# A change to a kernel

A Trainium2 kernel in raw Bass. Each change is traced through the code before it is run; then its result is given, and at the end why.

## The inputs

From the reference program:

~~~python
kernel_name = 'mk_seq_preln_d2_jaxref_r8_4a1d2a'
~~~

The reference program's inputs, by name, type and shape:

~~~text
L0_attn_hidden_states: float32 [2, 1024, 128]
L0_attn_Wq: float32 [128, 128]
L0_attn_bq: float32 [128]
L0_attn_Wk: float32 [128, 128]
L0_attn_bk: float32 [128]
L0_attn_Wv: float32 [128, 128]
L0_attn_bv: float32 [128]
L0_attn_rel_bias: float32 [32, 16]
L0_ffn_W_r: float32 [128, 128]
L0_ffn_W_k: float32 [128, 128]
L0_ffn_W_v: float32 [128, 128]
L0_ffn_mu_r: float32 [128]
L0_ffn_mu_k: float32 [128]
L1_attn_lmlg: float32 [128]
L1_attn_theta: float32 [128]
L1_attn_last_conv_init: float32 [128]
L1_attn_ln_w: float32 [128]
L1_attn_ln_b: float32 [128]
L1_attn_w1: float32 [128, 512]
L1_attn_b1: float32 [512]
L1_attn_w2: float32 [512, 128]
L1_attn_b2: float32 [128]
L1_ffn_gate_w: float32 [8, 128]
L1_ffn_w1: float32 [8, 352, 128]
L1_ffn_w3: float32 [8, 352, 128]
L1_ffn_w2: float32 [8, 128, 352]
~~~

## The kernel

This version passes the check below. Parts that the changes do not touch are left out, as marked.

~~~python
import concourse.bass as bass
from concourse import mybir
from concourse.alu_op_type import AluOpType as ALU
from contextlib import ExitStack
import numpy as np
F32 = mybir.dt.float32
F32R = mybir.dt.float32r
BF16 = mybir.dt.bfloat16
U32 = mybir.dt.uint32
ACT = mybir.ActivationFunctionType
AX = mybir.AxisListType
B, S, D = 2, 1024, 128
H = 16
DH = D // H
NB = 32
NBLK = S // 128
PAIRS = B * H // 2
BAND = 32
EPS = 1e-5
DIAG, EDGE, STEP, BASED = 0, 256, 416, 544
WCOLS = 800
NPARTS = 416
TERMS = 6
ROW_STEP = 48
ROW_MAX = 51
ROWS = 53
VW = DH + 1
SLOT_TILES = 23
ROUND = float(1.5 * 2 ** 23)
def buckets(n):
    n = np.maximum(n, 0)
    large = 16 + (np.log(np.maximum(n, 1).astype(np.float32) / np.float32(16)) / np.float32(np.log(2.0))
                  * np.float32(16)).astype(np.int32)
    return np.where(n < 16, n, np.minimum(large, NB - 1))
def bias_selectors():
    sel = np.zeros((NB, WCOLS), np.float32)
    for at, distances, base in ((DIAG, range(-127, 128), 0), (EDGE, range(1, 160), NB - 1), (STEP, [BAND] * 128, 0),
                                (BASED, range(-127, 128), NB - 1)):
        for c, n in enumerate(distances):
            sel[buckets(np.array(n)), at + c] += 1
            sel[base, at + c] -= 1
    return sel
def step_rows():
    rows = np.zeros((14, 2 * S), np.float32)
    rows[:3, S:] = 1
    rows[3:5] = 1
    rows[5:13] = np.triu(np.ones((128, 128), np.float32), 1).reshape(8, 2 * S)
    rows[13, :SLOT_TILES] = np.arange(SLOT_TILES)
    rows[13, 32:160] = np.arange(128)
    rows[13, 160:176] = np.tile(np.arange(NBLK), 2)
    rows[13, 176:192] = np.tile(np.arange(NBLK), 2) + np.repeat(np.arange(2) - 64, NBLK)
    return rows
class Pair:
    def __init__(self, turn, r):
        self.turn, self.r = turn, r
        self.set = r % 3
        self.use = r // 3 + turn
    def __add__(self, n):
        return Pair(self.turn, self.r + n)
    @property
    def n(self):
        return self.turn * 3 + self.r
class Chain:
    def __init__(self, eng, sem, base=0):
        self.eng, self.sem, self.base, self.k = eng, sem, base, 0
    def mark(self, ins):
        self.k += 1
        return ins.then_inc(self.sem, 1)
    def settle(self):
        self.eng.wait_ge(self.sem, self.base + self.k)
AHEAD = 6
MAX_AT = 12
RING = 2 * 16 + 1
KB_BUFS = 4
VALUES_AT = {4: ((0, 0),), 5: ((0, 1), (1, 0)), 6: ((1, 1),), 7: ((2, 0),), 8: ((2, 1),), 9: ((3, 0),), 10: ((3, 1),),
             11: ((4, 0),), 12: ((4, 1),), 13: ((5, 0),), 14: ((5, 1),), 15: ((6, 0),)}
VALUES_AFTER = {0: ((6, 1),), 1: ((7, 0),), 2: ((7, 1),)}
MIX_AT = {(14, 12): ("context", 0), (14, 13): ("context", 1), (15, 3): ("turn", 0), (15, 4): ("turn", 1),
          (15, 5): ("keys", 0), (15, 6): ("gate", 0), (15, 7): ("keys", 1), (15, 8): ("values", 0), (15, 9): ("gate", 1),
          (15, 11): ("values", 1)}
GATE_AT = (7, 10)
def ring_slot(j, half):
    return 2 * j + half + (1 if j >= MAX_AT else 0)
def ring_use(slot):
    if slot == 2 * MAX_AT:
        return None
    return divmod(slot - (1 if slot > 2 * MAX_AT else 0), 2)
def context_rows_out(sp, p, CT, CD, ctx_out):
    for a in range(2):
        for half in range(2):
            g = 32 * (2 * a + half)
            sp.dma_start(CD[bass.ds(p.n, 1), a, :, half * 512:half * 512 + 512].rearrange("o c t -> (o c) t"),
                         CT[g:g + VW, p.set, :]).then_inc(ctx_out[p.set], 16)
def context_in(sp, b, XT, XN, CD, ctx_in):
    at = b * (H * VW * S)
    sp.dma_start(XT[:, b * S:b * S + S], bass.AP(CD.tensor, at, [[VW * S, H], [S, DH], [1, S]])).then_inc(ctx_in, 16)
    sp.dma_start(XN[0:H, NBLK * b:NBLK * b + NBLK, :].rearrange("h n d -> h (n d)"),
                 bass.AP(CD.tensor, at + DH * S, [[VW * S, H], [1, S]])).then_inc(ctx_in, 16)
class Kept:
    def __init__(self, nc, ctx):
        def sb(name, shape):
            return ctx.enter_context(nc.sbuf_tensor("kept_" + name, shape, F32))
        self.ROWS = sb("rows", [128, 6, 512])
        self.X2, self.A, self.HH = ([self.ROWS[:, n + c, :].rearrange("p (g d) -> p g d", d=D) for c in range(2)]
                                    for n in (0, 2, 4))
        self.R2W, self.K2W = sb("r_prev", [D, D]), sb("k_prev", [D, D])
        self.MU1, self.B1 = sb("mu1", [128, 2]), sb("b1_sum", [128, 4])
        self.CR, self.CI, self.CI2 = sb("cr", [128, D]), sb("ci", [128, D]), sb("ci2", [128, D])
        self.W1, self.W2, self.W4, self.W5 = (sb(f"work{n}", [128, D]) for n in range(4))
def attention_block(nc, ctx, io, X, XT, XN, CT, CD, ID, later_loads, loaded, bv_added, ctx_out, ctx_in, wt, kept):
    (x, Wq, bq, Wk, bk, Wv, bv, rel, ident_d, flip_d, sel_d, rows_d) = io
    def dram(name, shape, dt=F32):
        return nc.dram_tensor(name, shape, dt, kind="Internal").ap()
    QD, KD = dram("q_parts", (B * D, 3, S), BF16), dram("k_parts", (B * D, 3, S), BF16)
    WD, WPD = dram("bias_vectors", (2 * H, WCOLS - EDGE)), dram("bias_parts", (2 * H, 3, NPARTS), BF16)
    SD = dram("step_rows", (2 * H, 5, S), BF16)
    MD = dram("row_maxima", (PAIRS, 2, 2, S), BF16)
    def sb(name, shape, dt=F32):
        return ctx.enter_context(nc.sbuf_tensor("sb_" + name, shape, dt))
    def pb(name, shape):
        return ctx.enter_context(nc.psum_tensor(name, shape, F32))
    def sem(name):
        return ctx.enter_context(nc.semaphore(name))
    WQ, WK, WV = sb("wq", [D, D]), sb("wk", [D, D]), sb("wv", [D, D])
    BQ, BQS, BK, BV = sb("bq_col", [D, 1]), sb("bq_scaled", [D, 1]), sb("bk_col", [D, 1]), sb("bv_rows", [128, D])
    REL, SEL = sb("rel", [NB, 2 * H]), sb("sel", [NB, WCOLS])
    FLIP, FLIP3, IDB = sb("flip", [128, 128]), sb("flip_3", [96, 128], BF16), sb("ident_b", [128, 128], BF16)
    KRB = sb("key_rows_b", [5, 2 * S], BF16)
    DELTA = sb("far_bias", [128, 2 * H])
    W, WP = sb("bias_w", [2 * H, WCOLS]), sb("bias_w_parts", [2 * H, 3, BASED], BF16)
    STEPS = sb("steps", [2 * H, 5, S], BF16)
    VH = sb("v_by_pair", [128, PAIRS, NBLK, 16])
    QP, KP = (kept.ROWS[:, n:n + 3, :].rearrange("p a t -> p (a t)").bitcast(BF16)
              .rearrange("p (c n t) -> p c n t", c=2, n=3) for n in (0, 3))
    QF, KF = sb("q_full", [128, 2, 512]), sb("k_full", [128, 2, 512])
    ST, MV = sb("ln_stats", [128, 16, 6]), sb("ln_mv", [128, 16, 2])
    VE, RSTD, MHALF = sb("ln_ve", [128, 16]), sb("ln_rstd", [128, 16]), sb("minus_half", [128, 16])
    QO, KO = sb("q_operand", [128, 3, S], BF16), sb("k_operand", [128, 3, 2 * S], BF16)
    TT, TP = sb("bias_tables", [128, 3, 2, 160]), sb("bias_table_parts", [96, 3, 2, 192], BF16)
    VB = sb("v_operand", [128, 3, 2, NBLK, 32])
    P = sb("probs", [128, KB_BUFS, 2, S])
    KR, WR = P[0:5, 3, :, :].rearrange("r c t -> r (c t)"), P[0:2 * H, 2, 0, 0:BASED]
    SC = sb("band_scores", [128, 2, 160])
    MX = sb("max_parts", [128, 3, 2, NBLK, 3])
    M, MHL = sb("row_max", [128, 2, NBLK]), sb("max_high_low", [128, 2, 2, NBLK], BF16)
    MR = sb("max_rows", [32, 128], BF16)
    PA = [pb(f"psA{n}", [128, 512]) for n in range(3)]
    PB = pb("psB", [128, 4 * 512])
    PV = pb("psV", [128, 512])
# ... lines 150 to 161 left out
    LOADS = 2 * (3 + 4 + 1) + 2 + 6
    MXN = [sb(f"m_xn_{c}", [128, 4, D]) for c in range(2)]
    X1 = [XT[:, S + 512 * m:S + 512 * m + 512].rearrange("p (g d) -> p g d", d=D) for m in range(2)]
    XNT = [sb(f"m_xnt_{c}", [128, 513]) for c in range(2)]
    RS, MST, MMV = sb("m_rs", [128, 2, 64]), sb("m_st", [128, 8, 6]), sb("m_mv", [128, 8, 2])
    MVE, MRSTD = sb("m_ve", [128, 2, 2, 4]), sb("m_rstd", [128, 2, 2, 4])
    R1W, K1W, L1W = wt["r"], wt["k"], wt["l1"]
    TURNED, KEYS = (PA[1], PA[2]), (PA[0], PA[2])
    GROUPS = range(4)
    def quarter_of(bank):
        return bank[:].rearrange("p (g d) -> p g d", g=4)
    def keys_of(full, m):
        return full[:, m, :].rearrange("p (g d) -> p g d", g=4)
    def quarter(n):
        return PB[:, 512 * n:512 * n + 512]
    Q_BANKS = (quarter(0), quarter(3), quarter(0), quarter(3))
    K_BANKS = (quarter(1), PA[0][:], quarter(1), quarter(0))
    V_BANKS = (quarter(2), PA[1][:], quarter(2), quarter(1))
    x_v = x.rearrange("b (n p) d -> p (b n) d", p=128)
    def load_keys(eng, p, heads=range(2)):
        for a in heads:
            at = p.n * (16 * 3 * S) + a * DH * 3 * S
            for row, n, part, step in ((0, 3 * DH, 0, S), (24, DH, 0, 3 * S), (32, DH, 1, 3 * S), (40, DH, 0, 3 * S)):
                row += 64 * a
                eng.dma_start(KO[row:row + n, p.set, :].rearrange("d (c t) -> d c t", c=2),
                              bass.AP(KD.tensor, at + part * S, [[step, n], [0, 2], [1, S]])
                              ).then_inc(ops_in[p.set], 16)
    def steady(eng, do_pair):
        do_pair(Pair(0, 0), first=True)
        for n in range(1, 14):
            do_pair(Pair(0, n))
        do_pair(Pair(0, 14), left=1)
        do_pair(Pair(0, 15), left=0)
    def next_tile(p, j, left):
        t = j + AHEAD
        if t < 16:
            return (p + 1, t) if left else (None, None)
        return (p + 2, t - 16) if left == 2 else (None, None)
    def tile_at(t):
        return 1 - t % 2, t // 2
    def score_bank(t, half):
        j = t - AHEAD if t >= AHEAD else t + 16 - AHEAD
        return PA[ring_slot(j, half) % 3]
    block = ctx.enter_context(nc.Block())
    @block.sync
    def _(sp):
# ... lines 208 to 227 left out
        def parts_out(c):
            b, half = c // 2, c % 2
            for dst, src, high, low, out in ((QD, QP, "q_high", f"q_low{b}", q_out), (KD, KP, "k_high", f"k_low{b}", k_out)):
                view = dst[b * D:b * D + D, :, half * 512:half * 512 + 512]
                sp.wait_ge(s[high], c + 1)
                sp.dma_start(view[:, 0:1, :], src[:, c % 2, 0:1, :]).then_inc(out[c], 16)
                sp.wait_ge(s[low], half + 1)
                sp.dma_start(view[:, 1:3, :], src[:, c % 2, 1:3, :]).then_inc(out[c], 16)
        def load_queries(p):
            for a in range(2):
                at = p.n * (16 * 3 * S) + a * DH * 3 * S
                for row, n, view in ((0, 3, [[3 * S, DH], [0, 3], [1, S]]), (24, 2, [[0, 2], [3 * S, DH], [1, S]]),
                                     (40, 1, [[3 * S, DH], [1, S]])):
                    row += 64 * a
                    sp.dma_start(QO[row:row + DH * n, p.set, :], bass.AP(QD.tensor, at + (3 - n) * S, view)
                                 ).then_inc(ops_in[p.set], 16)
        def load_steps(p):
            for a in range(2):
                sp.dma_start(QO[64 * a + ROW_STEP:64 * a + ROWS, p.set, :],
                             SD[bass.ds(p.n * 2 + a, 1)].rearrange("o r t -> (o r) t")).then_inc(ops_in[p.set], 16)
        def load_tables(p):
            for at, seg, n in ((0, BASED - EDGE, 128), (128, 0, 32)):
                sp.dma_start(TT[:, p.set, :, at:at + n], bass.AP(WD.tensor, p.n * (2 * (WCOLS - EDGE)) + seg,
                                                                 [[1, 128], [WCOLS - EDGE, 2], [1, n]])
                             ).then_inc(ops_in[p.set], 16)
            for a in range(2):
                for at, seg, n in ((0, DIAG + 96, 128), (128, DIAG + 96, 32), (160, EDGE, 32)):
                    sp.dma_start(TP[:, p.set, a, at:at + n],
                                 bass.AP(WPD.tensor, (p.n * 2 + a) * (3 * NPARTS) + seg, [[NPARTS, 3], [1, 32], [1, n]])
                                 ).then_inc(ops_in[p.set], 16)
        def maxima(p):
            sp.wait_ge(s["max_rows"], p.n + 1)
            sp.dma_start(MD.rearrange("n a h (t q) -> n (a h t) q", q=128)[bass.ds(p.n, 1)]
                         .rearrange("o r q -> (o r) q"), MR[:]).then_inc(s["max_out"], 16)
            sp.wait_ge(s["max_out"], p.n * 16 + 16)
            for a in range(2):
                sp.dma_start(QO[64 * a + ROW_MAX:64 * a + ROWS, p.set, :],
                             MD[bass.ds(p.n, 1), :, a, :].rearrange("o r t -> (o r) t")).then_inc(s["max_in"], 16)
        def context_out(p):
            sp.wait_ge(s["evac_done"], p.n + 1)
            context_rows_out(sp, p, CT, CD, ctx_out)
# ... lines 269 to 286 left out
        def do_pair(p, first=False, left=2):
# ... lines 288 to 294 left out
            if first:
                parts_out(2)
                parts_out(3)
                for c in range(2, 4):
                    sp.wait_ge(q_out[c], 32)
                    sp.wait_ge(k_out[c], 32)
            else:
                if p.n == 13:
                    for n in range(3):
# ... lines 304 to 310 left out
    def _(pool):
        pool.memset(MHALF[:], -0.5).then_inc(s["half_ready"], 1)
        pool.memset(FLIP3[:], 0.0).then_inc(s["flip_zero"], 1)
        pool.memset(STEPS[:, 3:5, :], 0.0).then_inc(s["steps_ready"], 1)
        pool.memset(VB[:], 0.0).then_inc(s["vb_zero"], 1)
        pool.wait_ge(s["vb_zero"], 1)
        pool.memset(VB[:, :, :, :, DH:DH + 1], 1.0).then_inc(s["vb_zero"], 1)
        pool.wait_ge(s["half_ready"], 1)
        for b in range(B):
            pool.wait_ge(s["x_ve"], b + 1)
            tiles = slice(NBLK * b, NBLK * b + NBLK)
            pool.tensor_tensor(RSTD[:, tiles], VE[:, tiles], MHALF[:, tiles], ALU.pow).then_inc(s["x_rstd"], 1)
        def values(p):
            for a in range(2):
                pool.tensor_copy(VB[:, p.set, a, :, 0:DH],
                                 VH[:, bass.ds(p.n, 1), :, a * DH:a * DH + DH].rearrange("p o n c -> p (o n) c")
                                 ).then_inc(s["vb_ready"], 1)
        pool.wait_ge(s["x_rstd"], 2)
        pool.wait_ge(s["v_read"], 2)
        pool.wait_ge(s["vb_zero"], 2)
        values(Pair(0, 0))
        for c in (2, 3):
            for full, parts, high, rest, mid, low, out in ((QF, QP, "q_high", "q_rest1", "q_mid1", "q_low1", q_out),
                                                           (KF, KP, "k_high", "k_rest1", "k_mid1", "k_low1", k_out)):
                full, (hi, mi, lo) = full[:, c % 2, :], (parts[:, c % 2, n, :] for n in range(3))
                pool.wait_ge(s[high], c + 1)
                pool.wait_ge(out[c % 2], 32)
                pool.tensor_tensor(full, full, hi, ALU.subtract).then_inc(s[rest], 1)
                pool.wait_ge(s[rest], c - 1)
                pool.tensor_copy(mi, full).then_inc(s[mid], 1)
                pool.wait_ge(s[mid], c - 1)
                pool.tensor_tensor(lo, full, mi, ALU.subtract).then_inc(s[low], 1)
        pool.wait_ge(s["flip_in"], 32)
        pool.wait_ge(s["xn_ready"], 16)
        pool.tensor_tensor(X[:], X[:], BV[:].rearrange("p (o d) -> p o d", o=1).to_broadcast([128, 16, D]), ALU.add
                           ).then_inc(bv_added, 1)
        for dst, src in later_loads:
            pool.dma_start(dst, src).then_inc(loaded, 16)
        def do_pair(p, first=False, left=2):
            if left:
                if not first:
                    pool.wait_ge(s["b_ready"], p.n * 16)
                values(p + 1)
        steady(pool, do_pair)
        for m in range(2):
            pool.wait_ge(s["m_ve"], m + 1)
            pool.tensor_tensor(MRSTD[:, m, 0, :], MVE[:, m, 0, :], MHALF[:, 0:4], ALU.pow).then_inc(s["m_rstd"], 1)
        for m in range(2):
            pool.wait_ge(s["m_ve2"], m + 1)
            pool.tensor_tensor(MRSTD[:, m, :, :], MVE[:, m, :, :], MHALF[:, 0:8].rearrange("p (w g) -> p w g", w=2),
                               ALU.pow).then_inc(s["m_rstd2"], 1)
# ... lines 362 to 398 left out
        def max_copy(p):
            act.wait_ge(s["max_psum"], p.n + 1)
            act.wait_ge(s["max_out"], p.n * 16)
            nc.scalar.copy(MR[:], PA[2 * MAX_AT % 3][0:32, 0:128]).then_inc(s["max_rows"], 1)
        def evacuate(p):
            act.wait_ge(s["pv_done"], p.n * NBLK + NBLK)
            act.wait_ge(ctx_out[p.set], p.use * 64 + 64)
            nc.scalar.copy(CT[:, p.set, :], PV[:]).then_inc(s["evac_done"], 1)
# ... lines 407 to 439 left out
    def _(pe):
# ... lines 441 to 446 left out
        def transposes(c):
            pe.wait_ge(s["xn_ready"], 4 * c + 4)
            if c == 0:
                pe.wait_ge(s["w_in"], 16 * 6)
            else:
                pe.wait_ge(s["xt_ready"], c)
            for n in range(4):
                ins = nc.tensor.transpose(PV[:, 128 * n:128 * n + 128], XN[:, 4 * c + n, :], ID[:])
            ins.then_inc(s["xt_psum"], 1)
# ... lines 456 to 477 left out
        def free_bank(turn, slot):
            before, p = slot - 3, turn
            if before < 0:
                before, p = before + RING, turn + -1
            use = ring_use(before)
            if use is None:
                pe.wait_ge(s["max_rows"], p.n + 2)
                return
            used = p.n * 32 + (32 + 2 * (use[0] + AHEAD) + use[1] + 1)
            pe.wait_ge(s["a_used"], used)
        def scores(turn, j, p, t, half, fresh=False):
            a, qb = tile_at(t)
            if t == 0 and half == 0:
                pe.wait_ge(ops_in[p.set], p.use * (16 * LOADS) + 16 * LOADS)
            slot = ring_slot(j, half)
            if not fresh:
                free_bank(turn, slot)
            at = 128 * qb + 128 + 512 * half
            nc.tensor.matmul(PA[slot % 3][:], QO[64 * a:64 * a + ROWS, p.set, 128 * qb:128 * qb + 128],
                             KO[64 * a:64 * a + ROWS, p.set, at:at + 512], start=True, stop=True
                             ).then_inc(s["a_ready"], 1)
        def scores_T(p, j, half, first):
            kb, a = j // 2, j % 2
            if half == 0 and not (first and j < 2):
                pe.wait_ge(s["exp_done"], p.n * 16 + (j - 1))
            lo = half * 512
            c0, c1 = max(lo, 128 * kb), min(lo + 512, 128 * kb + 160)
            nc.tensor.matmul(PB[:, 1024 * a + lo:1024 * a + lo + 512],
                             KO[64 * a:64 * a + ROWS, p.set, 128 * kb:128 * kb + 128],
                             QO[64 * a:64 * a + ROWS, p.set, lo:lo + 512], start=True, stop=c0 >= c1)
        def band_T(p, j):
            kb, a = j // 2, j % 2
            edge = kb not in (3, 7)
            for i in range(4):
                at, n = 1024 * a + 128 * kb + 32 * i, 128 - 32 * i
                table = TP[:, p.set, a, 0:n]
                if i == 3 and edge:
                    n, table = 64, TP[:, p.set, a, 128:192]
                ins = nc.tensor.matmul(PB[32 * i:32 * i + 32, at:at + n], FLIP3[:, 96:128], table,
                                       start=False, stop=True, tile_position=(0, 32 * i))
            if kb == 3:
# ... lines 519 to 537 left out
        def max_transpose(turn, p, last=False):
            if not last:
                free_bank(turn, 2 * MAX_AT)
            pe.wait_ge(s["max_parts"], p.n + 1)
            nc.tensor.matmul(PA[2 * MAX_AT % 3][0:32, 0:128], MHL[:].rearrange("p a h t -> p (a h t)"), IDB[:],
                             start=True, stop=True).then_inc(s["max_psum"], 1)
        def mix(what, m):
            if what == "context":
                if m == 0:
# ... lines 547 to 554 left out
                    ins.then_inc(s["m_sums"], 1)
                else:
                    pe.wait_ge(s["max_rows"], 16)
                for g in GROUPS:
# ... lines 559 to 594 left out
        for t in range(16 + AHEAD):
            turn, j = (Pair(0, -2), t + 16 - AHEAD) if t < AHEAD else (Pair(0, -1), t - AHEAD)
            if t == 3:
                transposes(3)
# ... lines 599 to 631 left out
    def _(dve):
# ... lines 633 to 645 left out
        def normed(b):
            dve.wait_ge(s["x_rstd"], b + 1)
            for n in range(NBLK * b, NBLK * b + NBLK):
                nc.vector.tensor_scalar(XN[:, n, :], X[:, n, :], MV[:, n, 0:1], RSTD[:, n:n + 1],
                                        ALU.subtract, ALU.mult).then_inc(s["xn_ready"], 1)
# ... lines 651 to 681 left out
        def reversed_table(p, a, c0, c1):
            view = TT[:, p.set, a, 159 - c0:160 - c0]
            return bass.AP(view.tensor, view.offset, [list(view.ap[0]), [-1, c1 - c0]])
        def tile_max(p, t):
# ... lines 686 to 689 left out
            dve.wait_ge(s["a_ready"], p.n * 32 + (2 * t + 1))
            nc.vector.tensor_reduce(mx[:, 0:1], score_bank(t, 0)[:], AX.X, ALU.max).then_inc(s["a_used"], 1)
            ps, edge = score_bank(t, 1), 0 if qb else BAND
            if t > 1 or p.r:
                dve.wait_ge(s["a_used"], p.n * 32 + 2 * (t - 1))
            dve.wait_ge(s["a_ready"], p.n * 32 + (2 * t + 2))
            nc.vector.tensor_reduce(mx[:, 1:2], ps[:, 0:352 + edge], AX.X, ALU.max)
            nc.vector.tensor_tensor_reduce(SC[:, t % 2, edge:160], ps[:, 352 + edge:512], reversed_table(p, a, edge, 160),
                                           1.0, -3.0e38, ALU.add, ALU.max, mx[:, 2:3]).then_inc(s["a_used"], 1)
        def pair_max(p):
            dve.wait_ge(s["a_used"], p.n * 32 + 32)
            nc.vector.tensor_reduce(M[:], MX[:, p.set, :, :, :], AX.X, ALU.max).then_inc(s["m_step"], 1)
            if p.r:
                dve.wait_ge(s["max_psum"], p.n)
            dve.wait_ge(s["m_step"], p.n * 2 + 1)
            nc.vector.tensor_scalar(MHL[:, 0, :, :], M[:], -1.0, None, ALU.mult
                                    ).then_inc(s["m_step"], 1)
            dve.wait_ge(s["m_step"], p.n * 2 + 2)
            nc.vector.scalar_tensor_tensor(MHL[:, 1, :, :], M[:], -1.0, MHL[:, 0, :, :],
                                           ALU.mult, ALU.subtract).then_inc(s["max_parts"], 1)
# ... lines 710 to 714 left out
        def do_pair(p, first=False, left=2):
            for j in range(2 * NBLK):
                q, t = next_tile(p, j, left)
                if q:
                    tile_max(q, t)
                    if t == 15:
                        pair_max(q)
        steady(dve, do_pair)
        V = nc.vector
# ... lines 724 to 731 left out
        own.settle()
        V.tensor_scalar(kept.W4[:], kept.W5[:], 0.4999999, -0.4999999, ALU.min, ALU.max).then_inc(s["m_angle"], 1)
        for n, (now, prev) in enumerate(((R1W, kept.R2W), (K1W, kept.K2W))):
            V.tensor_scalar(prev[:], now[:], kept.MU1[:, n:n + 1], None, ALU.mult).then_inc(s["m_weights"], 1)
# ... lines 736 to 745 left out
        def x1(m):
            dve.wait_ge(s["m_ctx"], m + 1)
            V.tensor_tensor(X1[m].rearrange("p g (h w) -> p g h w", w=DH),
                            (PA[2], PA[0])[m][:].rearrange("p (g h w) -> p g h w", g=4, w=DH),
                            RS[:, m, :].rearrange("p (g h o) -> p g h o", g=4, o=1).to_broadcast([128, 4, H, DH]),
                            ALU.mult).then_inc(s["m_x1"], 1)
            dve.wait_ge(s["m_x1"], m + 1)
            own.mark(V.tensor_tensor(X1[m], X1[m], X[:, 4 * m:4 * m + 4, :], ALU.add))
            own.settle()
        def stats(m, src, second):
# ... lines 756 to 763 left out
            if second:
                own.mark(ins)
                ins = V.tensor_scalar(MVE[:, m, 1, :], var, 1.0 + EPS, EPS * EPS, ALU.mult, ALU.add)
                own.settle()
            ins.then_inc(s["m_ve2" if second else "m_ve"], 1)
        def normed_group(m, src, dst, w):
            for g in GROUPS:
                yield V.tensor_scalar(dst[:, g, :], src[:, g, :], MMV[:, 4 * m + g, 0:1], MRSTD[:, m, w, g:g + 1],
                                      ALU.subtract, ALU.mult)
# ... lines 773 to 786 left out
        for m in range(2):
            dve.wait_ge(s["m_k"], m + 1)
            V.tensor_scalar(QF[:, m, :], KEYS[m][:], 0.0, None, ALU.max).then_inc(s["m_relu"], 1)
            dve.wait_ge(s["m_relu"], m + 1)
            V.tensor_tensor(KF[:, m, :], QF[:, m, :], QF[:, m, :], ALU.mult).then_inc(s["m_ka"], 1)
# ... lines 792 to 798 left out
            stats(m, kept.X2[m], True)
        for m in range(2):
            dve.wait_ge(s["m_rstd2"], m + 1)
            for w, dst in ((1, kept.HH[m]), (0, kept.A[m])):
                for ins in normed_group(m, kept.X2[m], dst, w):
                    own.mark(ins)
            own.settle()
            for n, op in ((3, ALU.mult), (4, ALU.add)):
                own.mark(V.tensor_tensor(kept.HH[m], kept.HH[m], wt["rows"][:, n, :].rearrange("p (o d) -> p o d", o=1)
                                         .to_broadcast([128, 4, D]), op))
                own.settle()
        dve.wait_ge(s["m_gamma"], 2)
        dve.wait_ge(s["m_cosine"], 1)
        init = wt["rows"][:, 2, :]
        own.mark(V.tensor_tensor(kept.CR[:], kept.W2[:], kept.W5[:], ALU.mult))
        own.mark(V.tensor_tensor(kept.W1[:], kept.W2[:], kept.W2[:], ALU.mult))
        own.mark(V.tensor_tensor(kept.W4[:], kept.W5[:], kept.W5[:], ALU.mult))
        own.settle()
        own.mark(V.tensor_tensor(kept.CI[:], kept.CR[:], init, ALU.mult))
        own.mark(V.tensor_scalar(kept.W2[:], kept.W4[:], 2.0, -1.0, ALU.mult, ALU.add))
        own.mark(V.tensor_tensor(kept.W5[:], kept.W1[:], init, ALU.mult))
        own.settle()
        own.mark(V.tensor_tensor(kept.CI2[:], kept.W5[:], kept.W2[:], ALU.mult))
        own.settle()
FF = 512
NE, HID = 8, 352
MROWS = (128, 128, 96)
CH = 4
HALF = NBLK
START = (-22, -19, 0, 3)
FIRST = (22, 22, 0, 0)
AT = {"ctx": 0, "x1": 1, "stats1": 3, "rstd1": 5, "norm1": 6, "turn1": 8, "xnt": 9, "k_r": 10, "relu": 12, "v": 14,
      "x2": 15, "stats2": 17, "rstd2": 19, "norm2": 20, "spiral": 22, "prev": 24, "stats4": 26, "rstd4": 28,
      "norm4": 29, "turn2": 31, "h2t": 32, "up": 33, "down": 37, "x3": 40, "stats5": 41, "rstd5": 43, "norm5": 44,
      "turn3": 46, "xmt": 47, "logits": 48, "top": 49, "gap": 50, "gates": 51}
LAST = START[-1] + AT["gates"] + 3
TILES = 2 * SLOT_TILES
TILES_FROM = START[1] + AT["gates"] + 5
SLOTS = TILES_FROM + TILES + 5
TABLE = 3 * SLOT_TILES
RING_X, RING_Y = 8, 5
GATHERED, SCATTERED = 6, 3
def tail_weights(nc, ctx, w):
    def sb(name, shape, dt=F32):
        return ctx.enter_context(nc.sbuf_tensor("wt_" + name, shape, dt))
    t = {"r": sb("r", [D, D]), "k": sb("k", [D, D]), "v": sb("v", [D, D]),
         "mu": sb("mu", [D, 2]), "rows": sb("rows", [128, 6, D]), "ln": sb("ln", [D, 2]), "l1": sb("l1", [D, FF]),
         "b1": sb("b1", [128, 4]), "l2": sb("l2", [128, 4, D]), "gate": sb("gate", [D, NE]),
         "iota": sb("iota", [128, NE]), "tri": sb("tri", [128, 128]), "numbers": sb("numbers", [128, 192]), "lane": sb("lane", [128, 1]),
         "w1": sb("w1", [D, NE, HID]), "w3": sb("w3", [D, NE, HID]), "w2": sb("w2", [128, NE, 3, D])}
    loads = [(t["r"][:], w["W_r"]), (t["k"][:], w["W_k"]), (t["v"][:], w["W_v"]),
             (t["mu"][:, 0:1], w["mu_r"].rearrange("(p o) -> p o", o=1)),
             (t["mu"][:, 1:2], w["mu_k"].rearrange("(p o) -> p o", o=1)),
             (t["ln"][:, 0:1], w["ln_w"].rearrange("(p o) -> p o", o=1)),
             (t["ln"][:, 1:2], w["ln_b"].rearrange("(p o) -> p o", o=1)),
             (t["l1"][:], w["l1_w1"]), (t["b1"][:], w["b1"]),
             (t["l2"][:], w["l1_w2"].rearrange("(m p) d -> p m d", p=128)),
             (t["gate"][:], w["gate_w"]), (t["iota"][:], w["iota"].partition_broadcast(128)),
             (t["tri"][:], w["rows"][5:13, :].rearrange("r (q c) -> (r q) c", c=128)),
             (t["numbers"][:], w["rows"][13, 0:192].partition_broadcast(128)),
             (t["lane"][:], w["rows"][13, 32:160].rearrange("(p o) -> p o", o=1)),
             (t["w1"][:], w["w1"]), (t["w3"][:], w["w3"])]
    for n, name in enumerate(("lmlg", "theta", "init", "ln_w", "ln_b", "b2")):
        loads.append((t["rows"][:, n, :], w[name].partition_broadcast(128)))
    for m, rows in enumerate(MROWS):
        loads.append((t["w2"][0:rows, :, m, :], w["w2"][:, 128 * m:128 * m + rows, :].rearrange("e p d -> p e d")))
    return t, loads
def tail_block(nc, ctx, t, kept, ident, X, XT, XN_ALL, CT, CD, ctx_out, ctx_in, out):
    def sb(name, shape, dt=F32):
        return ctx.enter_context(nc.sbuf_tensor("t_" + name, shape, dt))
    names = ("own_v own_p sums xn1 t1 xnt k_psum r_psum relu ka gate_r v_psum h_norm a_norm prev "
             "xn4 t4 h2t up_hid hid l2_psum xm t5 xmt logits gap gap_tanh weights ones e12 ranks te "
             "one_hots table hx_psum hx u_psum v_up silu hm y_psum ys own_a").split()
    s = {n: ctx.enter_context(nc.semaphore("t_" + n)) for n in names}
    def sems(name, n):
        return [ctx.enter_context(nc.semaphore(f"t_{name}{k}")) for k in range(n)]
    pos_ready, xm_out = sems("pos_ready", 2), sems("xm_out", CH)
    x_in, y_out = sems("x_in", RING_X), sems("y_out", RING_Y)
    y_in, stored = sems("y_in", 4), sems("stored", 2)
    ve_ready, rstd_ready, nb_ready = (sems(n, CH) for n in ("ve", "rstd", "nb"))
    XMD = [nc.dram_tensor(f"rows_x{h}", (S, D), F32, kind="Internal").ap() for h in range(2)]
    YD = [nc.dram_tensor(f"rows_y{h}", (2 * S, D), F32, kind="Internal").ap() for h in range(2)]
    def per_chunk(name, shape):
        return [sb(f"{name}{c}", shape) for c in range(CH)]
    def second_batch(name, shape, first=(None, None)):
        return list(first) + [sb(f"{name}{c}", shape) for c in (2, 3)]
    XN, KR, KA, TH, Y = (per_chunk(n, [128, 4, D]) for n in ("xn", "kr", "ka", "th", "y"))
    X1 = second_batch("x1", [128, 4, D])
    X2, A, HH = (second_batch(n, [128, 4, D], first) for n, first in (("x2", kept.X2), ("a", kept.A), ("hh", kept.HH)))
    XNT = second_batch("xnt", [128, 513])
    U, H2T, XMT, XY = KR, KR, KA, TH
    HIDT = [sb(f"hidt{n}", [128, 4, 512]) for n in range(2)]
    G = [sb(f"prev{n}", [128, 4, D]) for n in range(2)]
    XM = XN_ALL
    RS, ST = per_chunk("rs", [128, 64]), per_chunk("st", [128, 4, 6])
    MV, VE, RSTD, NB = (per_chunk(n, shape) for n, shape in (("mv", [128, 4, 2]), ("ve", [128, 2, 4]),
                                                             ("rstd", [128, 2, 4]), ("nb", [128, 2, 4])))
    MHALF, HOLD = sb("mhalf", [128, 8]), sb("hold", [128, 1])
    R1W, R2W, K1W, K2W, L1W, B1 = t["r"], kept.R2W, t["k"], kept.K2W, t["l1"], kept.B1
    CR, CI, CI2 = kept.CR, kept.CI, kept.CI2
    TRI, ONES = sb("tri", [128, 128], BF16), sb("ones", [128, 128], BF16)
    LG, M8, I8 = per_chunk("lg", [128, 4, 8]), per_chunk("m8", [128, 4, 8]), [sb(f"i8{c}", [128, 4, 8], U32) for c in range(CH)]
    IF, DL, EX = per_chunk("if", [128, 4, 2]), per_chunk("dl", [128, 4]), per_chunk("ex", [128, 4])
    RW, EW = sb("rw", [128, 16]), sb("ew", [128, 16])
    E1, E2 = sb("e1", [128, 16, NE]), sb("e2", [128, 16, NE])
    E12 = sb("e12", [128, 2, HALF + 1, NE], BF16)
    TL, CUM, BASE, OH = (sb(n, [128, 2, NE]) for n in ("tl", "cum", "base", "one8"))
    POSE, PQ, PF = sb("pos_e", [128, HALF, NE]), sb("pos_q", [128, 2, HALF, NE]), sb("pos_f", [128, 2, HALF])
    TILE, LANE = sb("slot_tile", [128, 2 * HALF]), sb("slot_lane", [128, 2 * HALF])
    IN_LANE = sb("in_lane", [128, 2 * HALF, 128], BF16)
    IN_TILE, WHO = sb("in_tile", [128, 2 * HALF, SLOT_TILES], BF16), sb("who", [128, 2 * HALF, 3, SLOT_TILES], BF16)
    WHOF, TOKF = sb("who_f", [128, 3, SLOT_TILES]), sb("token_f", [128, 2, SLOT_TILES])
    TOK, PLACE = ([sb(f"{n}{h}", [128, SLOT_TILES], U32) for h in range(2)] for n in ("token", "place"))
    CMP, TEF = sb("cmp", [128, SLOT_TILES, NE]), sb("te_f", [128, SLOT_TILES])
    TE = [sb(f"te{h}", [128, SLOT_TILES], U32) for h in range(2)]
    XS, YS = sb("xs", [128, RING_X, D]), sb("ys", [128, RING_Y, D])
    SU, HM, HX = sb("su", [128, 2, HID]), sb("hm", [128, 2, 384]), CT
    YG = XT[:].rearrange("p (j d) -> p j d", d=D)
    BANK = [ctx.enter_context(nc.psum_tensor(f"bank{n}", [128, 512], F32)) for n in range(8)]
    R0, R1 = BANK[0::2], BANK[1::2]
    U_PS, V_PS, HX_PS, Y_PS = BANK[0:4]
    RANK, WHO_PS = (R1[1], R1[3]), (R0[1], R0[3])
    LMLG, THETA, INIT, LNW, LNB, B2 = (t["rows"][:, n, :] for n in range(6))
    GROUPS = range(4)
    COMBINE = SLOT_TILES + 8
    MIXED = (2, 2, 0, 0)
    def wide(row):
        return row.rearrange("p (o d) -> p o d", o=1).to_broadcast([128, 4, D])
    def flat(tile):
        return tile[:].rearrange("p g d -> p (g d)")
    def quarter(bank):
        return bank[:].rearrange("p (g d) -> p g d", g=4)
    def chunks_at(slot):
        return [(c, slot - START[c]) for c in range(CH) if START[c] + FIRST[c] <= slot <= START[c] + AT["gates"]]
    def half_at(slot, after):
        return [h for h in range(2) if slot == START[2 * h + 1] + AT["gates"] + (after, 1 + 2 * after)[h]]
    def tile_at_slot(slot):
        n = slot - TILES_FROM - 2
        return [n] if -2 <= n < TILES + 3 else []
    out_v = out.rearrange("b (n p) d -> p (b n) d", p=128)
    block = ctx.enter_context(nc.Block())
    @block.sync
    def _(sp):
        context_rows_out(sp, Pair(0, 15), CT, CD, ctx_out)
        for n in range(3):
            sp.wait_ge(ctx_out[n], 64 + 64 * (6 - (n > 0)))
        context_in(sp, 1, XT, XN_ALL, CD, ctx_in)
        def rows_out(c):
            sp.wait_ge(s["xm"], c + 1)
            sp.dma_start(XMD[c // 2].rearrange("(n p) d -> p n d", p=128)[:, 4 * (c % 2):4 * (c % 2) + 4, :],
                         XM[:, 4 * c:4 * c + 4, :]).then_inc(xm_out[c], 16)
        def results_in(h):
            for b in range(RING_Y):
                sp.wait_ge(y_out[b], 16 * len(range(b, (h + 1) * SLOT_TILES, RING_Y)))
            for g in range(4):
                if h:
                    sp.wait_ge(s["weights"], CH + g + 1)
                sp.dma_start(YG[:, 4 * g:4 * g + 4, :], YD[h].rearrange("(j p) d -> p j d", p=128)[:, 4 * g:4 * g + 4, :]
                             ).then_inc(y_in[g], 16)
        def half_out(h):
            for n in range(4):
                i = HALF * h + 2 * n
                sp.wait_ge(s["weights"], CH + i // 2 + 1)
                sp.dma_start(out_v[:, i:i + 2, :], X[:, i:i + 2, :]).then_inc(stored[h], 16)
        for c in range(CH):
            rows_out(c)
        for h in range(2):
            results_in(h)
            half_out(h)
        for h in range(2):
            sp.wait_ge(stored[h], 64)
    @block.gpsimd
    def _(pool):
        own = Chain(pool, s["own_p"])
        own.mark(pool.memset(MHALF[:], -0.5))
        own.mark(pool.memset(ONES[:], 1.0))
        own.mark(pool.memset(E12[:, :, HALF:HALF + 1, :], 0.0))
        own.mark(pool.memset(OH[:], 1.0))
        own.mark(pool.memset(HM[:, :, HID:384], 0.0))
        own.settle()
        pool.tensor_copy(TRI[:], t["tri"][:]).then_inc(s["ones"], 1)
        def rstd(c, n):
            pool.wait_ge(ve_ready[c], n + 1 - MIXED[c])
            w = 2 if n == 1 else 1
            pool.tensor_tensor(RSTD[c][:, 0:w, :], VE[c][:, 0:w, :], MHALF[:, 0:4 * w].rearrange("p (w g) -> p w g", w=w),
                               ALU.pow).then_inc(rstd_ready[c], 1)
        def gather(n):
            h, k = divmod(n, SLOT_TILES)
            if k == 0:
                pool.wait_ge(pos_ready[h], 1)
                pool.wait_ge(xm_out[2 * h], 16)
                pool.wait_ge(xm_out[2 * h + 1], 16)
            if n >= RING_X:
                pool.wait_ge(s["hx_psum"], n - RING_X + 1)
            pool.indirect_dma_start(XS[:, n % RING_X, :], None, XMD[h],
                                    bass.IndirectOffsetOnAxis(TOK[h][:, k:k + 1], 0)).then_inc(x_in[n % RING_X], 16)
        def scatter(n):
            h, k = divmod(n, SLOT_TILES)
            pool.wait_ge(s["ys"], n + 1)
            pool.indirect_dma_start(YD[h], bass.IndirectOffsetOnAxis(PLACE[h][:, k:k + 1], 0), YS[:, n % RING_Y, :], None,
                                    bounds_check=2 * S - 1, oob_is_err=False).then_inc(y_out[n % RING_Y], 16)
        for slot in range(SLOTS):
            for c, k in chunks_at(slot):
                if k == AT["rstd1"]:
                    rstd(c, 0)
                if k == AT["rstd2"]:
                    rstd(c, 1)
                if k == AT["prev"] and c < 2:
                    own.mark(pool.tensor_tensor(G[c][:], HH[c][:], wide(CR[:]), ALU.mult))
                    own.settle()
                    pool.tensor_tensor(G[c][:], G[c][:], wide(CI2[:]), ALU.add).then_inc(s["prev"], 1)
                if k == AT["rstd4"]:
                    rstd(c, 2)
                if k == AT["rstd5"]:
                    rstd(c, 3)
            for n in tile_at_slot(slot):
                if 0 <= n - SCATTERED < TILES:
                    scatter(n - SCATTERED)
                if n == -2:
                    for m in range(GATHERED - 1):
                        gather(m)
                elif n + GATHERED < TILES:
                    gather(n + GATHERED)
    @block.scalar
    def _(act):
        own = Chain(act, s["own_a"])
        def normed(c, n, src, dst, w=0):
            for g in GROUPS:
                ins = nc.scalar.activation(dst[:, g, :], src[:, g, :], ACT.Identity, scale=RSTD[c][:, w, g:g + 1],
                                           bias=NB[c][:, w, g:g + 1])
            return ins
        def step(c, k):
            if k == AT["norm1"]:
                act.wait_ge(nb_ready[c], 1)
                normed(c, 0, X1[c], XN[c]).then_inc(s["xn1"], 1)
            if k == AT["xnt"]:
                act.wait_ge(s["t1"], c - 1)
                if c % 2:
                    act.wait_ge(s["xnt"], c - 2)
                    own.mark(nc.scalar.copy(XNT[c][:, 0:1], XNT[c - 1][:, 512:513]))
                nc.scalar.copy(XNT[c][:, 1:513], R0[c][:]).then_inc(s["xnt"], 1)
            if k == AT["relu"]:
                act.wait_ge(s["k_psum"], c - 1)
                nc.scalar.activation(flat(KR[c]), R0[c][:], ACT.Relu).then_inc(s["relu"], 1)
                act.wait_ge(s["r_psum"], c - 1)
                nc.scalar.activation(flat(TH[c]), R1[c][:], ACT.Tanh, scale=0.5).then_inc(s["gate_r"], 1)
                act.wait_ge(s["relu"], c - 1)
                nc.scalar.activation(flat(KA[c]), flat(KR[c]), ACT.Square).then_inc(s["ka"], 1)
            if k == AT["norm2"]:
                act.wait_ge(nb_ready[c], 2)
                normed(c, 1, X2[c], HH[c], w=1).then_inc(s["h_norm"], 1)
                normed(c, 1, X2[c], A[c]).then_inc(s["a_norm"], 1)
# ... lines 1051 to 1072 left out
        def tile_silu(n):
            if 0 <= n < TILES:
                act.wait_ge(s["u_psum"], n + 1)
                if n >= 2:
                    act.wait_ge(s["hm"], n - 1)
                nc.scalar.activation(SU[:, n % 2, :], U_PS[:, 0:HID], ACT.Silu).then_inc(s["silu"], 1)
        def tile_turned(n):
            at = slice(0 if n >= 1 else 384, 512 if n + 2 < TILES else 384)
            if n <= TILES:
                act.wait_ge(s["hx_psum"], n + 3)
                nc.scalar.copy(HX[:, n % 3, at], HX_PS[:, at]).then_inc(s["hx"], 1)
        for slot in range(SLOTS):
            for n in tile_at_slot(slot):
                tile_silu(n)
# ... lines 1087 to 1091 left out
    def _(pe):
        def transpose4(src, dst):
            for g in GROUPS:
                ins = nc.tensor.transpose(dst[:, 128 * g:128 * g + 128], src[:, g, :], ident[:])
            return ins
# ... lines 1097 to 1151 left out
        def ranks(h):
            pe.wait_ge(s["ones"], 1)
            pe.wait_ge(s["e12"], h + 1)
            pe.wait_ge(s["xmt"], 2 * h + 2)
            e, to = E12[:, h], RANK[h][:, 0:NE * (HALF + 1)]
            nc.tensor.matmul(to, TRI[:], e.rearrange("p n e -> p (n e)"), start=True, stop=False)
            for j in range(HALF):
                n = HALF - j
                ins = nc.tensor.matmul(to[:, NE * (j + 1):].rearrange("p (n e) -> p n e", e=NE), ONES[:],
                                       e[:, j:j + 1, :].to_broadcast([128, n, NE]), start=False, stop=j == HALF - 1)
            ins.then_inc(s["ranks"], 1)
        def who(h):
            pe.wait_ge(s["one_hots"], h + 1)
            for j in range(2 * HALF):
                ins = nc.tensor.matmul(WHO_PS[h][:, 0:TABLE], IN_LANE[:, j, :], WHO[:, j, :, :].rearrange("p a q -> p (a q)"),
                                       start=j == 0, stop=j == 2 * HALF - 1)
            ins.then_inc(s["table"], 1)
        experts = {}
        def tile_up(n):
            if 0 <= n < TILES:
                h, k = divmod(n, SLOT_TILES)
                if k == 0:
                    pe.wait_ge(s["te"], h + 1)
# ... lines 1175 to 1182 left out
        def tile_down(n):
            if -2 < n <= TILES + 1:
                pe.wait_ge(s["hx"], n + 2)
            if 1 <= n <= TILES:
                pe.wait_ge(s["hm"], n)
                for m in range(3):
                    ins = nc.tensor.transpose(HX_PS[:, 128 * m:128 * m + 128], HM[:, (n - 1) % 2, 128 * m:128 * m + 128],
                                              ident[:])
            if n + 2 < TILES:
                x = n + 2
                pe.wait_ge(x_in[x % RING_X], 16 * (x // RING_X) + 16)
                ins = nc.tensor.transpose(HX_PS[:, 384:512], XS[:, x % RING_X, :], ident[:])
            if n <= TILES:
                ins.then_inc(s["hx_psum"], 1)
            if 2 <= n < TILES + 2:
                y = n - 2
                pe.wait_ge(s["hx"], y + 4)
# ... lines 1200 to 1205 left out
                ins.then_inc(s["y_psum"], 1)
        for slot in range(SLOTS):
            for n in tile_at_slot(slot):
                tile_up(n)
# ... lines 1210 to 1218 left out
    def _(dve):
        V = nc.vector
# ... lines 1221 to 1236 left out
        def shift(c, n):
            w = 2 if n == 1 else 1
            mean = MV[c][:, :, 0:1].rearrange("p g o -> p o g").to_broadcast([128, w, 4])
            dve.wait_ge(rstd_ready[c], n + 1 - MIXED[c])
            V.scalar_tensor_tensor(NB[c][:, 0:w, :], mean, -1.0, RSTD[c][:, 0:w, :], ALU.mult, ALU.mult
                                   ).then_inc(nb_ready[c], 1)
        def step(c, k):
# ... lines 1244 to 1270 left out
            if k == AT["spiral"]:
                if c < 2:
                    own.mark(V.tensor_tensor(U[c][:], HH[c][:], wide(CI[:]), ALU.add))
                else:
                    dve.wait_ge(s["h_norm"], c - 1)
                    own.mark(V.tensor_tensor(HH[c][:], HH[c][:], wide(LNW), ALU.mult))
# ... lines 1277 to 1302 left out
            if k == AT["top"]:
# ... lines 1304 to 1306 left out
                for g in GROUPS:
                    own.mark(V.max(M8[c][:, g, :], LG[c][:, g, :]))
                own.settle()
                V.tensor_tensor(DL[c][:], M8[c][:, :, 1], M8[c][:, :, 0], ALU.subtract).then_inc(s["gap"], 1)
# ... lines 1311 to 1319 left out
                if c % 2:
                    own.settle()
                    h = c // 2
                    V.tensor_tensor(E12[:, h, 0:HALF, :], E1[:, HALF * h:HALF * h + HALF, :],
                                    E2[:, HALF * h:HALF * h + HALF, :], ALU.add).then_inc(s["e12"], 1)
            if k == AT["gates"]:
                dve.wait_ge(s["gap_tanh"], c + 1)
                own.mark(V.tensor_scalar(RW[:, 4 * c:4 * c + 4], EX[c][:], -0.5, 0.5, ALU.mult, ALU.add))
                V.tensor_scalar(EW[:, 4 * c:4 * c + 4], EX[c][:], 0.5, 0.5, ALU.mult, ALU.add).then_inc(s["weights"], 1)
        def places(h):
# ... lines 1330 to 1355 left out
            if h:
                dve.wait_ge(s["table"], h)
            own.mark(V.tensor_tensor(IN_TILE[:], repeated(t["numbers"][:, 0:SLOT_TILES]), spread(TILE[:], SLOT_TILES),
                                     ALU.is_equal))
            own.settle()
            own.mark(V.tensor_scalar(WHO[:, :, 0, :], IN_TILE[:], t["lane"][:, 0:1], None, ALU.mult))
            for n in range(2):
                own.mark(V.tensor_tensor(WHO[:, :, n + 1, :], IN_TILE[:],
                                         spread(t["numbers"][:, 160 + 16 * n:176 + 16 * n], SLOT_TILES), ALU.mult))
            own.mark(V.tensor_tensor(IN_LANE[:], repeated(t["numbers"][:, 32:160]), spread(LANE[:], 128), ALU.is_equal))
            own.settle()
            V.memset(HOLD[:], 0.0).then_inc(s["one_hots"], 1)
            own.mark(V.tensor_tensor(CMP[:], cum.rearrange("p (o e) -> p o e", o=1).to_broadcast([128, SLOT_TILES, NE]),
                                     t["numbers"][:, 0:SLOT_TILES].rearrange("p (n o) -> p n o", o=1)
                                     .to_broadcast([128, SLOT_TILES, NE]), ALU.is_le))
            own.settle()
            own.mark(V.tensor_reduce(TEF[:], CMP[:], AX.X, ALU.add))
# ... lines 1373 to 1377 left out
        def repeated(row):
            return row.rearrange("p (o c) -> p o c", o=1).to_broadcast([128, 2 * HALF, row.shape[1]])
        def spread(column, n):
            return column.rearrange("p (j o) -> p j o", o=1).to_broadcast([128, 2 * HALF, n])
        def who(h):
            dve.wait_ge(s["table"], h + 1)
            own.mark(V.tensor_copy(WHOF[:], WHO_PS[h][:, 0:TABLE].rearrange("p (a q) -> p a q", a=3)))
            own.settle()
            own.mark(V.scalar_tensor_tensor(TOKF[:, 0, :], WHOF[:, 1, :], 128.0, WHOF[:, 0, :], ALU.mult, ALU.add))
            own.settle()
            own.mark(V.scalar_tensor_tensor(TOKF[:, 1, :], WHOF[:, 2, :], 128.0, TOKF[:, 0, :], ALU.mult, ALU.add))
            own.mark(V.tensor_copy(TOK[h][:], TOKF[:, 0, :]))
            own.settle()
            V.tensor_scalar(PLACE[h][:], TOKF[:, 1, :], float(64 * 128), None, ALU.add).then_inc(pos_ready[h], 1)
            dve.wait_ge(pos_ready[h], 1)
        def tile_hidden(n):
            if 0 <= n < TILES:
                dve.wait_ge(s["silu"], n + 1)
                dve.wait_ge(s["v_up"], n + 1)
                if n >= 2:
                    dve.wait_ge(s["hx_psum"], n + 2)
                V.tensor_tensor(HM[:, n % 2, 0:HID], SU[:, n % 2, :], V_PS[:, 0:HID], ALU.mult).then_inc(s["hm"], 1)
        def tile_result(n):
            if 2 <= n < TILES + 2:
                y = n - 2
                dve.wait_ge(s["y_psum"], y + 1)
                if y >= RING_Y:
                    dve.wait_ge(y_out[y % RING_Y], 16 * (y // RING_Y))
                V.tensor_copy(YS[:, y % RING_Y, :], Y_PS[:, 0:128]).then_inc(s["ys"], 1)
        def combine(h):
            for n in range(HALF):
                i = HALF * h + n
                if n % 2 == 0:
                    dve.wait_ge(y_in[n // 2], 16 * h + 16)
                own.mark(V.scalar_tensor_tensor(X[:, i, :], YG[:, 2 * n, :], RW[:, i:i + 1], X[:, i, :], ALU.mult, ALU.add))
                own.settle()
                ins = V.scalar_tensor_tensor(X[:, i, :], YG[:, 2 * n + 1, :], EW[:, i:i + 1], X[:, i, :], ALU.mult, ALU.add)
                if n % 2:
                    ins.then_inc(s["weights"], 1)
        for slot in range(SLOTS):
            for n in tile_at_slot(slot):
                tile_hidden(n)
# ... lines 1420 to 1430 left out
def program(nc, a, out):
    ctx = ExitStack()
    with ctx:
        X = ctx.enter_context(nc.sbuf_tensor("x", [128, B * NBLK, D], F32))
        XT = ctx.enter_context(nc.sbuf_tensor("xn_T", [128, B * S], F32))
        XN = ctx.enter_context(nc.sbuf_tensor("xn", [128, 16, D], F32))
        CT = ctx.enter_context(nc.sbuf_tensor("context_T", [128, 3, 512], F32))
        ID = ctx.enter_context(nc.sbuf_tensor("sb_ident", [128, 128], F32))
        CD = nc.dram_tensor("context_rows", (PAIRS, 2, VW, S), F32, kind="Internal").ap()
        loaded, bv_added, ctx_in = (ctx.enter_context(nc.semaphore(n)) for n in ("loaded", "bv_added", "ctx_in"))
        ctx_out = [ctx.enter_context(nc.semaphore(f"ctx_out{n}")) for n in range(3)]
# ... lines 1442 to 1449 left out
            def _(pool):
                pool.sem_clear(range(ctx_out[2].num + 1, 256))
        with ExitStack() as tail:
            tail_block(nc, tail, weights, kept, ID, X, XT, XN, CT, CD, ctx_out, ctx_in, out)
def kernel(**inputs):
# ... lines 1455 to 1474 left out
    aps = {n[3:]: nc.dram_tensor(n, a.shape, _mybir.dt.from_np(a.dtype), kind="ExternalInput").ap()
           for n, a in arrays.items()}
    out = nc.dram_tensor("out", (B, S, D), F32, kind="ExternalOutput").ap()
# ... lines 1478 to 1481 left out
~~~

## The check

Each version is built for the chip and then run in the instruction-level simulator with its race detector on. The run must end, and the outputs must be finite and agree with the reference within bounds. A version can fail by a data race, a semaphore race, a deadlock, NaN or inf, wrong values, a read of memory that it has not written, or a refusal by the build. The simulator fills memory that was never written with NaN and refuses most reads of bytes that still belong to an earlier tile. The race detector takes semaphore waits and drains, with what follows from them, as order. Queue order serves between TensorE's matmuls and transposes, except in the row-tile case below; on another engine it does not order a compute instruction's write after an earlier compute instruction's read, whatever the distance. It also counts as data races, when nothing orders them, two engines on one PSUM bank and 32-partition quadrant, reads included; two matmuls from different row tiles of one tiling mode into one bank and quadrant; and two Pool instructions in which different Q7 cores both read or both write the same 16 partitions, the cores being counted from each operand's start partition. A wait on an engine's compute instruction covers its earlier compute instructions. Most reads of SBUF or PSUM bytes last written under another tensor's name are refused, padding included.

## Change 1, to the kernel above

~~~diff
--- before.py
+++ after.py
@@ -825,7 +825,7 @@
 MROWS = (128, 128, 96)
 CH = 4
 HALF = NBLK
-START = (-22, -19, 0, 3)
+START = (-22, -19, 6, 9)
 FIRST = (22, 22, 0, 0)
 AT = {"ctx": 0, "x1": 1, "stats1": 3, "rstd1": 5, "norm1": 6, "turn1": 8, "xnt": 9, "k_r": 10, "relu": 12, "v": 14,
       "x2": 15, "stats2": 17, "rstd2": 19, "norm2": 20, "spiral": 22, "prev": 24, "stats4": 26, "rstd4": 28,
@@ -935,6 +935,10 @@
     def tile_at_slot(slot):
         n = slot - TILES_FROM - 2
         return [n] if -2 <= n < TILES + 3 else []
+    def gathers_at(slot):
+        table = START[CH - 1] + AT["gates"] + 4
+        return [n for n in range(TILES)
+                if slot == max(TILES_FROM, TILES_FROM + 2 + n - GATHERED, table if n >= SLOT_TILES else 0)]
     out_v = out.rearrange("b (n p) d -> p (b n) d", p=128)
     block = ctx.enter_context(nc.Block())
     @block.sync
@@ -1014,11 +1018,8 @@
             for n in tile_at_slot(slot):
                 if 0 <= n - SCATTERED < TILES:
                     scatter(n - SCATTERED)
-                if n == -2:
-                    for m in range(GATHERED - 1):
-                        gather(m)
-                elif n + GATHERED < TILES:
-                    gather(n + GATHERED)
+            for n in gathers_at(slot):
+                gather(n)
     @block.scalar
     def _(act):
         own = Chain(act, s["own_a"])
~~~

### Trace

1. Hunks in order.
 - Hunk 1: `START` for chunks 2 and 3 goes from 0, 3 to 6, 9. It moves the issue slot of every step of those chunks, plus `LAST` and `half_at` for h = 1. `TILES_FROM` uses `START[1]` and stays.
 - Hunk 2: new `gathers_at(slot)`, a Python list of tile numbers. It touches no buffer itself.
 - Hunk 3: on the Pool queue, the gather issue rule inside the tile loop is replaced by a loop over `gathers_at(slot)`, placed after that slot's scatter. It touches `XS`, `x_in[0..7]`, and the waits on `pos_ready`, `xm_out` and `hx_psum` inside `gather`.

2. Constants. `AT["gates"]` = 51, so `TILES_FROM` = -19 + 51 + 5 = 37, `TILES` = 46, and `SLOTS` = 37 + 46 + 5 = 88. A tile number n sits at slot 39 + n. `LAST` goes from 57 to 63. `half_at(slot, after)` for h = 1 goes from 55 + 2·after to 61 + 2·after. The last gates step (chunk 3) moves from slot 54 to 60. All of this is still below 88, so no chunk step falls off the loop.

3. Do shared counters keep their order when chunks 2 and 3 move later? Waits such as `s["t1"], c - 1` and `s["e12"], h + 1` count chunks in index order. Chunks 0 and 1 finish at slots 29 and 32, while chunk 2 starts at 6 and chunk 3 at 9. Moving 2 and 3 later by the same amount keeps 0, 1, 2, 3 for each step and keeps the gap of 3 between 2 and 3. `s["weights"]` needs the four gates before `combine(0)`. `combine(0)` needs `y_in`, whose loads wait for all 23 first-half scatters; result 22 is written at tile 24, slot 63, against the last gates at slot 60. The call line of `combine` is left out, but the data it needs comes after slot 60.

4. Do PSUM banks clash under the new overlap? `R0 = BANK[0::2]` and `R1 = BANK[1::2]` give chunk 2 banks 4 and 5 and chunk 3 banks 6 and 7, where the printed lines index by c. `U_PS, V_PS, HX_PS, Y_PS` are banks 0 to 3. `RANK[1]` is bank 7 and `WHO_PS[1]` bank 6. The tile banks and the late-chunk banks are disjoint, so a longer overlap adds no pairing on the printed lines. The left-out parts of the chunk steps cannot be checked.

5. Which gathers fall at which slot? `table` = 9 + 51 + 4 = 64. For n < 23 the slot is max(37, 33 + n):
 - n = 0..4 at 37, n = 5 at 38, n = 22 at 55. The removed code put 0..4 at n = -2 (slot 37), and `gather(n + 6)` at slot 39 + n, which for gather 5 is slot 38. These agree.
 - For n ≥ 23 the slot is max(33 + n, 64): gathers 23 to 31 all land at slot 64, gather 32 at 65, gather 45 at 78. The removed code had gather 23 at slot 56, after scatter 14.
 Each of 0..45 is issued once and in ascending order, so `x_in[n % 8]` counts remain consistent. The removed block itself held no wait; the waits live in `gather`.

6. Can the burst 23..31 satisfy its own ring waits? `gather(31)` needs `hx_psum` ≥ 24. `tile_down(n)` gives the (n + 3)th increment, so that is `tile_down(21)`. `tile_down(21)` itself takes x = 23, which is gather 23, issued earlier in the burst. Within the burst alone this is satisfiable; the question moves to what stands ahead of gather 23 on Pool.

7. What does Pool execute before gather 23? Each slot first runs `scatter(n - SCATTERED)` with `SCATTERED` = 3. Slot 56 (n = 17): scatter 14. Slot 60 (n = 21): scatter 18. Slot 61 (n = 22): scatter 19. Slots 62, 63 and 64: scatters 20, 21 and 22, and only then gather 23. Between slot 56 and slot 63 no gather is issued: gather 22 went out at slot 55.
 `scatter(19)` begins with `pool.wait_ge(s["ys"], n + 1)`, so it needs `ys` ≥ 20.

8. Who supplies `ys` = 20? On DVE, `tile_result(21)` has y = 19: `dve.wait_ge(s["y_psum"], y + 1)` needs `y_psum` ≥ 20, then the copy increments `ys`. `y_psum` is incremented once per tile at the end of `tile_down(n)` for 2 ≤ n < 48, so increment 20 comes from `tile_down(21)`.

9. Does `tile_down(21)` reach that increment? Its printed order on PE is:
 - `pe.wait_ge(s["hx"], n + 2)`, that is ≥ 23;
 - `pe.wait_ge(s["hm"], n)` and three transposes of `HM`;
 - `if n + 2 < TILES`: x = 23, `pe.wait_ge(x_in[x % RING_X], 16 * (x // RING_X) + 16)`, that is `x_in[7]` ≥ 48;
 - only then y = 19, `pe.wait_ge(s["hx"], y + 4)`, the left-out multiply lines, and `ins.then_inc(s["y_psum"], 1)`.
 `x_in[7]` is incremented by gathers 7, 15 and 23, 16 each. Before gather 23 it stops at 32.

10. The cycle: PE waits in `tile_down(21)` for gather 23. Gather 23 stands on Pool behind scatter 19. Scatter 19 waits for `ys` = 20. DVE's `tile_result(21)` waits for `y_psum` = 20, which stands behind PE's wait. Does any left-out line open it? The call lines of `tile_down` and `tile_result` are left out, but the cycle does not rest on their slots: inside the one printed function the x = 23 wait precedes the y = 19 increment, and increments of `y_psum` come in y order. Semaphore waits hold each engine's own instruction stream, so Pool cannot skip scatter 19 to issue gather 23. No other printed line increments `x_in` or `ys`.

11. Was the earlier order free of this? Gather 23 stood behind scatter 14, which needs `ys` ≥ 15 from `tile_down(16)`, whose x is 18. Gather 18 was issued at slot 51. That closes, so the counting agrees with the passing version, and the cycle is new.

12. Could something else fail before the stop? At the stop, 19 tiles (0 to 18) have results. Memory accesses up to there: gathers 0 to 22 keep their slots, ring waits and `pos_ready[0]`. The first-half scatters keep their order. Chunks 2 and 3 wait on the same semaphores as before. `results_in(0)` cannot begin, since `y_out` never reaches its totals, so `YG` over `XT` is not overwritten early. No new operand or allocation appears, so nothing new is offered to the builder to refuse.

13. The delayed gathers do not close: the prefetch distance runs out at tile 21, while Pool insists on scatters 19 to 22 first. This is met on every schedule, because it follows from program order on PE and Pool. The run is forecast to stop with PE, DVE and Pool (and SP behind them) waiting on each other.

Verdict before the run: it deadlocks (chance of passing: 3 in 100).

### Result

The version deadlocked.

~~~text
DeadlockException: Deadlock detected!
simulate(): machine quiescent with 8 timeline(s) still parked — deadlock:
  Core 0: PL waits for DVE, DVE waits for PE, PE waits for PL.
  Core 0: PL is stuck at I-8437 (RegisterMove, just before kernel.py:1002): t_ys (Sem244) is 19 and must be >= 20. DVE I-12227 (TensorCopy, kernel.py:1407) would add 1, but comes 1 instruction after I-12226, where DVE is stuck; 26 more instructions would add to it.
  Core 0: DVE is stuck at I-12226 (EventSemaphore, just before kernel.py:1407): t_y_psum (Sem243) is 19 and must be >= 20. PE I-10377 (Matmult, kernel.py:1205) would add 1, but comes 7 instructions after I-10354, where PE is stuck; 26 more instructions would add to it.
  Core 0: PE is stuck at I-10354 (Matmult, kernel.py:1195): t_x_in7 (Sem199) is 32 and must be >= 48. PL I-8457 (DMACopy, kernel.py:997) would add 16, but comes 11 instructions after I-8437, where PL is stuck; 2 more instructions would add to it.
  Core 0: SP is stuck at I-8196 (EventSemaphore, just before kernel.py:960): t_y_out0 (Sem198) is 64 and must be >= 80. PL I-8442 (DMACopy, kernel.py:1002) would add 16, but comes 3 instructions after I-8437, where PL is stuck; 5 more instructions would add to it.
  Core 0: ACT is stuck at I-8895 (TensorCopy, kernel.py:1084): t_hx_psum (Sem237) is 23 and must be >= 24. PE I-10354 (Matmult, kernel.py:1195) would add 1, but PE is stuck at it; 25 more instructions would add to it.
~~~

## Trying a fix

Step 10 found it: PL at t_ys 19 of 20 is scatter 19, DVE at t_y_psum 19 of 20 is result 19, and PE at t_x_in7 32 of 48 lacks gather 23. Tiles must start six slots later too, because DVE's second table moved as well.

~~~diff
--- before.py
+++ after.py
@@ -834,5 +834,5 @@
 LAST = START[-1] + AT["gates"] + 3
 TILES = 2 * SLOT_TILES
-TILES_FROM = START[1] + AT["gates"] + 5
+TILES_FROM = START[1] + AT["gates"] + 11
 SLOTS = TILES_FROM + TILES + 5
 TABLE = 3 * SLOT_TILES
~~~

TILES_FROM becomes 43. Gathers 23 to 25 issue at slot 64 behind scatter 16, which needs only tile_down(18) and gather 20. Chunks 2 and 3 regain their old distance to the tiles, so DVE likely reaches who(1) before tile_result(21). SLOTS becomes 94. The risk lies in left-out call lines, such as a combine slot not counted from TILES_FROM; COMBINE suggests that it is, so passing is likely. Chance of passing: 86 in 100.

The patched version passed the check.

The run confirms that the patched version finishes and agrees with the reference; it was not run on a chip. The patch cures the fault: gather 23 now precedes scatter 19. "Tiles must start six slots later too" is not shown: for the printed cycle four are enough, since they put scatter 18, and not 19, ahead of gather 23 at slot 64. Whether DVE's second table needs more than four rests on left-out call lines. Given up: all 46 tiles stand six slots later, and with that the longer overlap of chunks 2 and 3 with the tiles.

## Why change 1 failed

The rule comes from the code: each engine's waits block its own later instructions, so a prefetch may not stand behind a drain that needs a result produced after the wait for that prefetch. Before the change, gather 23 at slot 56 stood behind scatter 14 and ahead of scatter 19. The Trainium skill's architecture page says that each engine has its own instruction stream and that engines synchronize only through semaphores, so a chip would hang too (not run).

The trace in hindsight. Steps 7 to 10 decided it: scatter 19 ahead of gather 23, and the x = 23 wait ahead of the y = 19 increment. The message bears them out. Steps 3 and 4 rested partly on left-out call lines and chunk steps; the stop settles neither for the failing version. The patched version keeps the same `START` and passes, but with `TILES_FROM` at 43 it restores the old distance between chunks 2 and 3 and the tiles, so it does not test the longer overlap of step 4. Step 10 rightly did not depend on the left-out call lines.

To carry over. When a prefetch is postponed on a queue that also drains results, find the first consumer that waits for the late item and check that no drain ahead of it on that queue needs a result which the consumer produces after that wait.
